# A change to a kernel

A Trainium2 kernel in raw Bass. Each change is traced through the code before it is run; then its result is given, and at the end why.

## The inputs

The reference program's inputs, by name, type and shape:

~~~text
x: float32 [32, 128, 128]
ctx_1024: float32 [32, 128, 128]
g_xattn: float32 [4]
g_ffn: float32 [4]
L0_xattn_Wq: float32 [128, 1024]
L0_xattn_bq: float32 [1024]
L0_xattn_Wk: float32 [128, 1024]
L0_xattn_bk: float32 [1024]
L0_xattn_Wv: float32 [128, 1024]
L0_xattn_bv: float32 [1024]
L0_xattn_Wo: float32 [1024, 128]
L0_xattn_bo: float32 [128]
L0_ffn_gate_w: float32 [8, 128]
L0_ffn_w1: float32 [8, 128, 128]
L0_ffn_b1: float32 [8, 128]
L0_ffn_w2: float32 [8, 128, 128]
L0_ffn_b2: float32 [8, 128]
L0_ffn_w3: float32 [8, 128, 128]
L0_ffn_b3: float32 [8, 128]
L0_ffn_sw1: float32 [256, 128]
L0_ffn_sw2: float32 [256, 128]
L0_ffn_sw3: float32 [128, 256]
L1_xattn_igate_kernel: float32 [384, 4]
L1_xattn_igate_bias: float32 [4]
L1_xattn_fgate_kernel: float32 [384, 4]
L1_xattn_fgate_bias: float32 [4]
L1_xattn_rms_scale: float32 [32]
L1_ffn_gate_w: float32 [8, 128]
L1_ffn_lb_bias: float32 [8]
L1_ffn_expert_gate_w: float32 [8, 64, 128]
L1_ffn_expert_up_w: float32 [8, 64, 128]
L1_ffn_expert_down_w: float32 [8, 128, 64]
L1_ffn_shared_gate_w: float32 [128, 128]
L1_ffn_shared_up_w: float32 [128, 128]
L1_ffn_shared_down_w: float32 [128, 128]
L2_xattn_ln_m_g: float32 [128]
L2_xattn_ln_m_b: float32 [128]
L2_xattn_ln_l_g: float32 [128]
L2_xattn_ln_l_b: float32 [128]
L2_xattn_Wq: float32 [128, 1024]
L2_xattn_Wkv: float32 [128, 2048]
L2_xattn_Wout: float32 [1024, 128]
L2_ffn_router_w: float32 [8, 128]
L2_ffn_router_b: float32 [8]
L2_ffn_fc1_w: float32 [8, 512, 128]
L2_ffn_fc1_b: float32 [8, 512]
L2_ffn_fc2_w: float32 [8, 128, 512]
L2_ffn_fc2_b: float32 [8, 128]
L2_ffn_layer_scale: float32 [8, 128]
L3_xattn_Wq: float32 [128, 128]
L3_xattn_Wk: float32 [128, 128]
L3_ffn_ln1_weight: float32 [128]
L3_ffn_ln1_bias: float32 [128]
L3_ffn_ln2_weight: float32 [128]
L3_ffn_ln2_bias: float32 [128]
L3_ffn_qkv_weight: float32 [192, 128]
L3_ffn_proj_weight: float32 [128, 128]
L3_ffn_router_weight: float32 [128, 8]
L3_ffn_moe_w1: float32 [8, 128, 256]
L3_ffn_moe_w2: float32 [8, 256, 128]
~~~

## The kernel

This version passes the check below. Parts that the changes do not touch are left out, as marked.

~~~python
from contextlib import ExitStack
import numpy as np
import concourse.bass as bass
from concourse import mybir
F32 = mybir.dt.float32
BF16 = mybir.dt.bfloat16
ALU = mybir.AluOpType
ACT = mybir.ActivationFunctionType
AX = mybir.AxisListType
ds = bass.ds
P = 128
NB = 32
# ... lines 13 to 16 left out
BANK = 512
LN_EPS = 1e-5
class Chain:
    def __init__(self, eng, sem, base=0):
        self.eng, self.sem, self.base, self.n = eng, sem, base, 0
    def __call__(self, ins):
        ins.then_inc(self.sem, 1)
        self.n += 1
        self.eng.wait_ge(self.sem, self.base + self.n)
    def steps(self, n):
        assert self.n == n, (self.n, n)
def wait_apart(eng, sem):
    eng.sem_inc(sem, 1)
def per_row(ap, n):
    return ap.unsqueeze(2).to_broadcast([ap.shape[0], ap.shape[1], n])
# ... lines 32 to 65 left out
class Fetched:
# ... lines 67 to 72 left out
    def start(self, eng):
        self.started = True
        for tile, src in self.loads:
            eng.dma_start(tile, src).then_inc(self.arrived, 16)
    def wait(self, eng):
        eng.wait_ge(self.arrived, 16 * len(self.loads))
# ... lines 79 to 470 left out
def l0_attention(nc, k):
    H, DK = 16, 64
    C = H * DK // P
    SC = 1.0 / DK ** 0.5
    BODY, LAST_LAG = 2, 2
    LOOPS = (NB - 1 - LAST_LAG) // BODY
    with ExitStack() as ctx:
# ... lines 478 to 484 left out
        probs = [s.sb(f"probs{i}", [P, H, P]) for i in two]
# ... lines 486 to 488 left out
        nm = s.sb("nm", [P, H])
        sums, inv = ([s.sb(f"{n}{i}", [P, H]) for i in two] for n in ("sums", "inv"))
        score = [s.ps(f"score{i}", [P, BANK]) for i in range(4)]
# ... lines 492 to 502 left out
        def wait(eng, sem, q, per_tile, value):
            n = q * (BODY * per_tile) + value
            if not isinstance(q, int) or n >= 1:
                eng.wait_ge(sem, n)
        def schedule(eng, steps):
            def run(q, c):
                for step, behind in steps:
                    if not isinstance(q, int) or 0 <= q * BODY + c - behind < NB:
                        step(q, c - behind)
            for c in range(-1, LAST_LAG):
                run(0, c)
            with eng.Fori(0, LOOPS) as q:
                for c in range(LAST_LAG, LAST_LAG + BODY):
                    run(q, c)
            for c in range(LAST_LAG, NB + LAST_LAG - LOOPS * BODY):
                run(LOOPS, c)
        def tile(q, c):
            return (q * BODY + c) % NB
        with nc.Block() as block:
# ... lines 522 to 530 left out
            def _(pe):
# ... lines 532 to 552 left out
                def scores(q, c):
                    wait(pe, q_ready, q, 2, 2 * (c + 1))
                    wait(pe, k_ready, q, 2, 2 * (c + 1))
                    wait(pe, probs_done, q, H, H * c)
# ... lines 557 to 563 left out
                def apply(half):
                    def run(q, c):
                        if half == 0:
                            wait(pe, probs_done, q, H, H * (c + 1))
# ... lines 568 to 588 left out
            def _(act):
                w.wait(act)
                def exps(half):
                    def run(q, c):
                        for g in (2 * half, 2 * half + 1):
                            wait(act, nm_ready, q, 4, 4 * c + g + 1)
                            for h, chunk, i, p0 in heads(g):
                                act.activation(probs[c % 2][:, h, :], score[g][:, i * P:(i + 1) * P], ACT.Exp,
                                               bias=nm[:, h:h + 1], accum_out=sums[c % 2][:, h:h + 1]
                                               ).then_inc(probs_done, 1)
# ... lines 599 to 628 left out
            def _(dve):
# ... lines 630 to 632 left out
                def maxima(half):
                    def run(q, c):
                        for g in (2 * half, 2 * half + 1):
                            first = 8 * half + g % 2
                            wait(dve, s_mm, q, 4, 4 * c + g + 1)
                            dve.tensor_reduce(nm[:, first:first + 7:2], score[g][:, :].rearrange("p (h n) -> p h n", h=4),
                                              AX.X, ALU.max, negate=True).then_inc(nm_ready, 1)
# ... lines 640 to 655 left out
                def invert(q, c):
                    wait(dve, probs_done, q, H, H * (c + 1))
# ... lines 658 to 665 left out
                def measure(q, c):
# ... lines 667 to 681 left out
def l0_route(nc, k):
    with ExitStack() as ctx:
        s = Space(nc, ctx, "l0r", k)
        p, work, eq, mask = (s.sb(n, [P, NB, E]) for n in ("p", "work", "eq", "mask"))
# ... lines 686 to 692 left out
        with nc.Block() as block:
# ... lines 694 to 701 left out
            def _(dve):
                link = Chain(dve, chain)
                link(dve.tensor_reduce(red[:, :], k.logits[:, :, :], AX.X, ALU.max))
                dve.tensor_tensor(p[:, :, :], k.logits[:, :, :], per_row(red[:, :], E), ALU.subtract).then_inc(shifted, 1)
# ... lines 706 to 728 left out
def l0_mixture(nc, k):
# ... lines 730 to 733 left out
    with ExitStack() as ctx:
# ... lines 735 to 743 left out
        (xs_ready, h_mm, x3_mm, x2_mm, y_mm, silu_done, x3_ready, shared_ready, x2_out, masked, summed, y_used) = (
            s.sem(n) for n in ("xs_ready", "h_mm", "x3_mm", "x2_mm", "y_mm", "silu_done", "x3_ready", "shared_ready",
                               "x2_out", "masked", "summed", "y_used"))
# ... lines 747 to 750 left out
        with nc.Block() as block:
            zero_last_stage(block, k)
            @block.sync
            def _(sp):
                sp.wait_ge(k.code_out, 32)
                for g in range(NG):
                    i = g % 2
                    if g >= 2:
                        sp.wait_ge(xs_ready, (g - 1) * E)
                        sp.wait_ge(masked, (g - 1) * E)
# ... lines 761 to 765 left out
            def _(pool):
# ... lines 767 to 773 left out
                def add(g, e):
                    m = g * E + e
                    pool.wait_ge(masked, m + 1)
# ... lines 777 to 789 left out
            def _(pe):
# ... lines 791 to 797 left out
                def first(n):
# ... lines 799 to 865 left out
            def _(dve):
# ... lines 867 to 889 left out
                def mask(g, e):
                    dve.wait_ge(x2_out, out_of(g, e) + 1)
                    dve.scalar_tensor_tensor(out=z[e % 2][:, :], in0=code[g % 2][:, e, :], scalar=0.0, in1=z[e % 2][:, :],
                                             op0=ALU.is_ge, op1=ALU.mult).then_inc(masked, 1)
# ... lines 894 to 899 left out
                def measure(g):
# ... lines 901 to 923 left out
def l1_gates(nc, k):
    NH = 4
    with ExitStack() as ctx:
# ... lines 927 to 931 left out
        ig, fg, size, low, cum, a, top, neg, em = (s.sb(n, [P, P]) for n in (
# ... lines 933 to 945 left out
        with nc.Block() as block:
# ... lines 947 to 992 left out
            def _(act):
# ... lines 994 to 1008 left out
                act.activation(em[:, :], top[:, :], ACT.Exp, scale=-1.0).then_inc(ready, 1)
# ... lines 1010 to 1012 left out
            def _(dve):
# ... lines 1014 to 1060 left out
                dve.tensor_tensor(top[:, :], top[:, :], cum[:, :], ALU.add).then_inc(ready, 1)
# ... lines 1062 to 1068 left out
def l1_attention(nc, k):
# ... lines 1070 to 1072 left out
    with ExitStack() as ctx:
# ... lines 1074 to 1098 left out
        def wait_kept(eng, job):
            t, n = job // 4, job % 4
            if n == 1:
                eng.wait_ge(dve_kept, t + 1)
            else:
                eng.wait_ge(act_kept, 3 * t + max(n, 1))
        def wait_slot(eng, job):
            if job >= SLOTS:
                eng.wait_ge(kept_out[job % SLOTS], 16 * (job // SLOTS))
        def x_pair(b):
            return k.x[:, 2 * b:2 * b + 2, :].rearrange("p t (h d) -> p (t h) d", h=NH)
        with nc.Block() as block:
# ... lines 1111 to 1134 left out
            def _(pool):
# ... lines 1136 to 1141 left out
                def mask(b):
                    pool.wait_ge(m_loaded[b % RING], 16 * (b // RING + 1))
                    pool.tensor_tensor(shift[b % RING][:, :, :], shift[b % RING][:, :, :], per_group(future[:, :], 2), ALU.add
                                       ).then_inc(m_masked, 1)
# ... lines 1146 to 1148 left out
                def take_v(g):
# ... lines 1150 to 1242 left out
            def _(dve):
# ... lines 1244 to 1287 left out
                def measure(b):
# ... lines 1289 to 1309 left out
def l1_route(nc, k):
    with ExitStack() as ctx:
        s = Space(nc, ctx, "l1r", k)
        rows = s.sb("rows", [E, NB * P])
        p, rest, eq, mask = (s.sb(n, [P, NB, E]) for n in ("p", "rest", "eq", "mask"))
# ... lines 1315 to 1324 left out
        with nc.Block() as block:
            zero_last_stage(block, k)
            @block.sync
            def _(sp):
                for half in range(2):
                    cols = slice(half * NB // 2 * P, (half + 1) * NB // 2 * P)
# ... lines 1331 to 1342 left out
            def _(dve):
# ... lines 1344 to 1348 left out
                dve.tensor_tensor(mask[:, :, :], sel[0][:, :, :], sel[1][:, :, :], ALU.add).then_inc(mask_ready, 1)
# ... lines 1350 to 1353 left out
                link(dve.tensor_tensor(p[:, :, :], p[:, :, :], mask[:, :, :], ALU.mult))
                link(dve.tensor_tensor(p[:, :, :], p[:, :, :], per_row(red[:, :], E), ALU.mult))
                link(dve.tensor_reduce(part[:, 0, :], p[:, :, :].rearrange("p t e -> p e t"), AX.X, ALU.add))
                link(dve.tensor_reduce(part[:, 1, :], mask[:, :, :].rearrange("p t e -> p e t"), AX.X, ALU.add))
# ... lines 1358 to 1368 left out
            def _(pe):
                def turn(g):
                    if g >= TURNS:
                        pe.wait_ge(act_used if g % 2 else used, (g - TURNS) // 2 + 1)
                    for j in range(G4):
                        ins = pe.transpose(turned_ps[g % TURNS][0:E, j * P:(j + 1) * P], mask[:, g * G4 + j, :], k.ident[:, :])
# ... lines 1375 to 1383 left out
def l1_mixture(nc, k):
    PAIRS, NC, RING = E // 2, E // 2 + 1, 4
    with ExitStack() as ctx:
# ... lines 1387 to 1401 left out
        (scaled, next_scaled, g_mm, u_mm, y_mm, silu_done, masked, multiplied, y_used) = (
            s.sem(n) for n in ("scaled", "next_scaled", "g_mm", "u_mm", "y_mm", "silu_done", "masked", "multiplied", "y_used"))
        with nc.Block() as block:
            zero_last_stage(block, k)
            @block.sync
            def _(sp):
                def load(i):
                    g, c = i // PAIRS, i % PAIRS
                    if i >= RING:
                        sp.wait_ge(masked, i - RING + 1)
# ... lines 1412 to 1424 left out
            def _(pool):
# ... lines 1426 to 1429 left out
                for g in range(NG):
                    for c in range(PAIRS):
# ... lines 1432 to 1434 left out
                        pool.tensor_tensor(gate[n % 3][:, :], gate[n % 3][:, :], chosen[i % RING][:, :], ALU.mult
                                           ).then_inc(masked, 1)
# ... lines 1437 to 1509 left out
            def _(dve):
                w.wait(dve)
                for e in range(E):
                    rows = slice(64 * (e % 2), 64 * (e % 2) + 64)
# ... lines 1514 to 1537 left out
                for g in range(NG):
                    for c in range(NC):
                        n = g * NC + c
                        dve.wait_ge(u_mm, n + 1)
                        if c < PAIRS:
                            dve.wait_ge(masked, g * PAIRS + c + 1)
# ... lines 1544 to 1559 left out
def l2_attention(nc, k):
    H, DK, KV = 16, 64, 2 * P
    H8, Q4 = 8, 4
    SC = DK ** -0.5
    ROUNDS = NB * H // H8
    BODY, FIRST, LAST_LAG = 2, 4, 2
    LOOPS = (ROUNDS - 1 - FIRST) // BODY
    TILE = 1 / BODY
    two = range(2)
    with ExitStack() as ctx:
# ... lines 1570 to 1575 left out
        probs = [[s.sb(f"probs{i}{a}", [P, Q4, KV]) for a in two] for i in two]
        pT = [[s.sb(f"pT{a}{j}", [P, Q4, P]) for j in two] for a in two]
# ... lines 1578 to 1580 left out
        nm, sums, inv = ([[s.sb(f"{n}{i}{a}", [P, 2, 2]) for a in two] for i in two] for n in ("nm", "sums", "inv"))
# ... lines 1582 to 1584 left out
        (k_mm, q_mm, p_mm, v_mm, y_mm, s_mm, av_mm, k_ready, q_ready, p0_ready, p1_ready, v_ready, x_done,
         nm_ready, probs_done, inv_ready, scaled, t_ready, o_ready) = (s.sem(n) for n in (
             "k_mm", "q_mm", "p_mm", "v_mm", "y_mm", "s_mm", "av_mm", "k_ready", "q_ready", "p0_ready", "p1_ready",
             "v_ready", "x_done", "nm_ready", "probs_done", "inv_ready", "scaled", "t_ready", "o_ready"))
        def wait(eng, sem, q, per_round, value, most=None):
            n = q * int(BODY * per_round) + value
            if isinstance(q, int) and most is not None:
                n = min(n, most)
            if not isinstance(q, int) or n >= 1:
                eng.wait_ge(sem, n)
        def schedule(eng, steps):
            def run(q, c):
                for step, behind in steps:
                    if not isinstance(q, int) or 0 <= q * BODY + c - behind < ROUNDS:
                        step(q, c - behind)
            for c in range(-2, FIRST):
                run(0, c)
            with eng.Fori(0, LOOPS) as q:
                for c in range(FIRST, FIRST + BODY):
                    run(q, c)
            for c in range(FIRST, ROUNDS + LAST_LAG - LOOPS * BODY):
                run(LOOPS, c)
        def last(q, c):
            return isinstance(q, int) and q * BODY + c + 2 >= ROUNDS
        def part(step, a):
            return lambda q, c: step(q, c, a)
# ... lines 1611 to 1614 left out
        with nc.Block() as block:
            zero_last_stage(block, k)
            @block.sync
            def _(sp):
# ... lines 1619 to 1627 left out
                schedule(sp, [(load_keys, -2), (load_values, 0)])
            @block.gpsimd
            def _(pool):
                def scale(q, c, a):
                    wait(pool, inv_ready, q, 2, 2 * c + a + 1)
                    p = probs[c % 2][a]
                    pool.tensor_tensor(p[:, :, :], p[:, :, :],
                                       per_row(inv[c % 2][a][:, :, :].rearrange("p i o -> p (i o)"), KV), ALU.mult
# ... lines 1636 to 1640 left out
                schedule(pool, [(place_tile, 1), (part(scale, 0), 0), (part(scale, 1), 0)])
            @block.tensor
            def _(pe):
                w.wait(pe)
                def scores(q, c):
# ... lines 1646 to 1648 left out
                    for a in two:
                        wait(pe, probs_done, q, H8, H8 * (c - 1) + 4 * (a + 1))
                        for i in two:
                            for odd in two:
                                rows = slice(DK * odd, DK * odd + DK)
# ... lines 1654 to 1657 left out
                def apply(q, c):
# ... lines 1659 to 1663 left out
                    for a in two:
                        for i in two:
                            for j in two:
                                for odd in two:
                                    at = (2 * a + i) * P
                                    ins = pe.matmul(av_ps[DK * odd:DK * odd + DK, at:at + P], v[c % 2][:, j, Q4 * a + 2 * i + odd, :],
# ... lines 1670 to 1688 left out
                def turn_probs(q, c, a):
                    wait(pe, scaled, q, 2, 2 * c + a + 1)
                    for j in two:
# ... lines 1692 to 1699 left out
                        for h in range(Q4):
                            ins = pe.transpose(side[j][:, h * P:(h + 1) * P], probs[c % 2][a][:, h, j * P:(j + 1) * P],
                                               k.ident[:, :])
                        ins.then_inc(p_mm, 1)
                def values(q, c, a):
# ... lines 1705 to 1712 left out
                    at = DK * (H8 * (c % 2) + Q4 * a)
                    pe.matmul(side[2][:, 0:Q4 * DK], own_t[:, :], wv[:, at:at + Q4 * DK], start=True, stop=True
                              ).then_inc(v_mm, 1)
                def output(q, c):
                    wait(pe, o_ready, q, 1, c + 1)
                    wait(pe, p0_ready, q, 2, 2 * (c + 2), most=2 * ROUNDS)
                    if isinstance(q, int) and q * BODY + c == ROUNDS - 1:
# ... lines 1720 to 1724 left out
                schedule(pe, [(scores, 0), (apply, 2), (part(keys, 0), -1), (queries, -1), (part(keys, 1), -1),
# ... lines 1726 to 1728 left out
            def _(act):
                def exps(a, odd):
                    def run(q, c):
                        wait(act, nm_ready, q, 4, 4 * c + 2 * a + odd + 1)
                        wait(act, p_mm, q, 4, 4 * (c - 2) + 2 * (a + 1))
                        for i in two:
                            act.activation(probs[c % 2][a][:, 2 * i + odd, :], s_ps[a][odd][:, i * KV:(i + 1) * KV], ACT.Exp,
                                           bias=nm[c % 2][a][:, i, odd:odd + 1],
                                           accum_out=sums[c % 2][a][:, i, odd:odd + 1]).then_inc(probs_done, 1)
# ... lines 1738 to 1743 left out
                def take_p(q, c, a):
                    wait(act, p_mm, q, 4, 4 * c + 2 * a + 1)
                    wait(act, av_mm, q, 1, c)
                    act.activation(pT[a][0][:, :, :], side[0][:, :].rearrange("p (h s) -> p h s", h=Q4), ACT.Copy
# ... lines 1748 to 1753 left out
                schedule(act, [(exps(0, 0), 0), (exps(0, 1), 0), (take_output, 2), (part(take_keys, 0), -1), (exps(1, 0), 0),
                               (part(take_keys, 1), -1), (part(take_p, 0), 1), (exps(1, 1), 0), (part(take_p, 1), 1)])
            @block.vector
            def _(dve):
                def maxima(q, c):
                    for a in two:
                        for odd in two:
                            wait(dve, s_mm, q, 4, 4 * c + 2 * a + odd + 1)
                            dve.tensor_reduce(nm[c % 2][a][:, :, odd:odd + 1].rearrange("p i o -> p (i o)"),
                                              s_ps[a][odd][:, :].rearrange("p (i s) -> p i s", i=2),
                                              AX.X, ALU.max, negate=True).then_inc(nm_ready, 1)
# ... lines 1765 to 1769 left out
                def take_p(q, c, a):
                    wait(dve, p_mm, q, 4, 4 * c + 2 * a + 2)
                    wait(dve, av_mm, q, 1, c)
                    dve.tensor_copy(pT[a][1][:, :, :], side[1][:, :].rearrange("p (h s) -> p h s", h=Q4)
                                    ).then_inc(p1_ready, 1)
                def take_values(q, c, a):
                    wait(dve, v_mm, q, 2, 2 * c + a + 1)
                    wait(dve, av_mm, q, 1, c - 1)
                    dve.tensor_copy(v[c % 2][:, 1, Q4 * a:Q4 * a + Q4, :].rearrange("p h d -> p (h d)"), side[2][:, 0:Q4 * DK]
                                    ).then_inc(v_ready, 1)
                def invert(q, c, a):
                    wait(dve, probs_done, q, H8, H8 * c + 4 * (a + 1))
# ... lines 1782 to 1788 left out
                def measure(q, c):
# ... lines 1790 to 1793 left out
                schedule(dve, [(maxima, 0), (take_queries, -1), (part(invert, 0), 0), (part(take_p, 0), 1),
                               (part(take_values, 0), 1), (part(take_p, 1), 1), (part(take_values, 1), 1),
                               (part(invert, 1), 0), (add_output, 2), (measure, 2)])
def last_mixture(nc, k, name, gate, capacity, w):
    with ExitStack() as ctx:
# ... lines 1799 to 1815 left out
        with nc.Block() as block:
            zero_last_stage(block, k)
            @block.sync
            def _(sp):
                for g in range(NG):
                    tiles = slice(g * G4, (g + 1) * G4)
# ... lines 1822 to 1833 left out
            def _(pe):
                w.wait(pe)
                def hide(g, u):
                    e = u % E
                    for i in range(CH):
                        if u or not isinstance(g, int) or g:
# ... lines 1840 to 1842 left out
                def output(g, u):
                    pe.wait_ge(act_done, (g * E + u + 1) * CH)
                    if u >= OB or not isinstance(g, int) or g:
# ... lines 1846 to 1871 left out
            def _(act):
# ... lines 1873 to 1875 left out
                def activate(g, u):
                    if u >= 2 or not isinstance(g, int) or g:
# ... lines 1878 to 1887 left out
            def _(dve):
                link = Chain(dve, chain)
                link(dve.tensor_reduce(red[:, :], k.logits[:, :, :], AX.X, ALU.max))
                dve.tensor_tensor(p[:, :, :], k.logits[:, :, :], per_row(red[:, :], E), ALU.subtract).then_inc(shifted, 1)
# ... lines 1892 to 1894 left out
                link(dve.tensor_tensor(p[:, :, :], p[:, :, :], per_row(red[:, :], E), ALU.mult))
# ... lines 1896 to 1901 left out
                for i in range(2):
                    link(dve.tensor_tensor(eq[:, :, :] if i else rest[:, :, :], sel[i][:, :, :], per_row(best[i][:, :], E),
# ... lines 1904 to 1919 left out
                def add(g, u):
                    dve.wait_ge(o_mm, g * E + u + 1)
                    if u or not isinstance(g, int) or g:
# ... lines 1923 to 1933 left out
def l3_attention(nc, k):
    H, DA, ROUNDS = 16, 8, 4
    Q4, NQ = 4, 4
    SC = DA ** -0.5
    BODY = 4
    LAST_LAG = 3
    AHEAD = 4
    FIRST = BODY
    LOOPS = (NB - AHEAD - FIRST) // BODY
# ... lines 1943 to 1948 left out
    with ExitStack() as ctx:
# ... lines 1950 to 1955 left out
        v = [s.sb(f"v{i}", [P, H, DA + 1]) for i in range(4)]
        qT, kT = s.sb("qT", [P, P]), [s.sb(f"kT{i}", [P, Q4, P]) for i in two]
        score = [s.sb(f"score{i}", [P, H, P]) for i in range(4)]
        work = s.sb("work", [P, H, P])
        top = [s.sb(f"top{i}", [P, ROUNDS, H, 8]) for i in two]
        nm = [s.sb(f"nm{i}", [P, H]) for i in two]
        probs = [s.sb(f"probs{i}", [P, H, P]) for i in two]
        above = s.sb("above", [P, Q4, P])
        pT = [s.sb(f"pT{i}", [P, Q4, P]) for i in two]
        inv = s.sb("inv", [P, H])
        o_norm = s.sb("o_norm", [P, H, DA])
# ... lines 1967 to 1983 left out
        p, rest, eq = (spare(score[3], i * NE, NB, E) for i in range(3))
        sel = [spare(score[3], (3 + i) * NE, NB, E) for i in two]
        best = [spare(score[3], 5 * NE + i * NB, NB) for i in two]
        red = spare(score[3], 5 * NE + 2 * NB, NB)
        queued, carry, total, until = (spare(work, 2 * i * NE, *shape) for i, shape in enumerate((
            (2, NB, E), (E, LQ), (E, LQ), (E, LQ))))
        place = spare(score[2], 0, E, LQ)
# ... lines 1991 to 1996 left out
        o_ps = ov_ps[:, 0:H * (DA + 1)].rearrange("p (h d) -> p h d", h=H)
        k_loaded, v_loaded = ([s.sem(f"{n}_loaded{i}") for i in two] for n in "kv")
        (filled, v_ready, q_mm, q_ready, s_mm, s_ready, found, nm_ready, probs_done, compared,
         masked, p_mm, p_ready, av_mm, inv_ready, o_ready, x_done) = (s.sem(n) for n in (
             "filled", "v_ready", "q_mm", "q_ready", "s_mm", "s_ready", "found", "nm_ready",
             "probs_done", "compared", "masked", "p_mm", "p_ready", "av_mm", "inv_ready", "o_ready", "x_done"))
        (chain, carry_made, shifted, exped, queue_ready, counted, routed) = (s.sem(n) for n in (
            "chain", "carry_made", "shifted", "exped", "queue_ready", "counted", "routed"))
        (summed, h_mm, act_done, o_mm, y_ready, x_added, w_staged, wT_mm, wT_ready, bias_mm, bias_ready,
         base_step, measured, norm_step, norm_done, turned, cols_ready) = (s.sem(n) for n in (
             "summed", "h_mm", "act_done", "o_mm", "y_ready", "x_added", "w_staged", "wT_mm", "wT_ready",
             "bias_mm", "bias_ready", "base_step", "measured", "norm_step", "norm_done", "turned", "cols_ready"))
        FINDS = (2 * ROUNDS - 1) * H
        BASE_STEPS, NORM_STEPS = 3, 10
        def wait(eng, sem, q, per_element, value):
            n = q * int(BODY * per_element) + value
            if not isinstance(q, int) or n >= 1:
                eng.wait_ge(sem, n)
        def schedule(eng, steps, loops=LOOPS, first=-AHEAD):
            def run(q, c):
                for step, behind in steps:
                    if not isinstance(q, int) or 0 <= q * BODY + c - behind < NB:
                        step(q, c - behind)
            for c in range(first, FIRST):
                run(0, c)
            if loops:
                with eng.Fori(0, loops) as q:
                    for c in range(FIRST, FIRST + BODY):
                        run(q, c)
            for c in range(FIRST, NB + LAST_LAG - loops * BODY):
                run(loops, c)
# ... lines 2028 to 2035 left out
        def in_group(step, at):
            return lambda q, u: step(q, u // GT) if u % GT == at else None
        def output_bank(u, x):
            return early_ps if (u, x) == (0, 1) else o2_ps
        def for_part(step, n):
            return lambda q, c: step(q, c, n)
        with nc.Block() as block:
            zero_last_stage(block, k)
            @block.sync
            def _(sp):
                def load(q, c):
                    i = c % 2
                    wait(sp, s_mm, q, NQ, NQ * (c - 1))
# ... lines 2049 to 2053 left out
                schedule(sp, [(load, -2)])
                sp.wait_ge(o_mm, PARTS * NB)
                k.l3f_w.start(sp)
            @block.gpsimd
            def _(pool):
                pool.memset(carry[:, :, :], 1.0).then_inc(carry_made, 1)
                pool.wait_ge(carry_made, 1)
                pool.memset(carry[:, :, 0:1], 0.0).then_inc(carry_made, 1)
                for t in v:
                    pool.memset(t[:, :, :], 1.0).then_inc(filled, 1)
                pool.wait_ge(filled, 4)
                def negate_max(q, c):
                    wait(pool, found, q, FINDS, FINDS * (c + 1))
                    wait(pool, probs_done, q, H, H * (c - 1))
                    pool.tensor_scalar(nm[c % 2][:, :], top[c % 2][:, 0, :, 0:1].rearrange("p h o -> p (h o)"), -1.0,
                                       None, ALU.mult).then_inc(nm_ready, 1)
                def take_v(q, c):
                    wait(pool, v_loaded[c % 2], q, 8, 16 * (c // 2 + 1))
                    wait(pool, av_mm, q, NQ, NQ * (c - 3))
                    pool.tensor_scalar(v[c % 4][:, :, 0:DA], v_raw[c % 2][:, :].rearrange("p (h d) -> p h d", h=H),
                                       k.tg[:, 3:4], None, ALU.mult).then_inc(v_ready, 1)
                def mask(q, c):
                    for n in range(NQ):
# ... lines 2077 to 2087 stand in the diff
                                           ).then_inc(masked, 1)
                def add_attention(q, c):
                    wait(pool, o_ready, q, 1, c + 1)
                    xt = k.x[:, ds(tile(q, c), 1), :].rearrange("p o d -> p (o d)")
                    pool.tensor_tensor(xt, xt, o_norm[:, :, :].rearrange("p h d -> p (h d)"), ALU.add
                                       ).then_inc(x_done, 1)
                def stage_weights(q, g):
# ... lines 2095 to 2122 left out
                def norm_scale(q, g):
# ... lines 2124 to 2138 left out
                                       ).then_inc(norm_step, 1)
                    done(4)
                    pool.tensor_tensor(dif[:, :], dif[:, :], dif[:, :], ALU.mult).then_inc(norm_step, 1)
                    done(7)
                    pool.tensor_tensor(spread[:, :], spread[:, :], dif[:, :], ALU.add).then_inc(norm_step, 1)
                    done(8)
                    pool.tensor_tensor(rstd[:, :], spread[:, :], k.neg_half[:, 0:GT], ALU.pow).then_inc(norm_step, 1)
                    done(9)
                    pool.tensor_tensor(shift[:, :], mean[:, :], rstd[:, :], ALU.mult).then_inc(norm_step, 1)
                schedule(pool, [(negate_max, 1), (in_group(norm_scale, 1), 2 - AHEAD), (take_v, -1), (mask, 1),
                                (add_experts, 1 - AHEAD), (in_group(add_base, 1), -AHEAD),
                                (in_group(stage_weights, 0), -AHEAD), (add_attention, 3)], loops=0)
            @block.tensor
            def _(pe):
                w.wait(pe)
                wf.wait(pe)
                def queries(q, c):
                    wait(pe, s_ready, q, NQ, NQ * c)
                    wait(pe, q_ready, q, 1, c)
                    wait(pe, cols_ready, q, GROUP, c // GT + 1)
                    pe.matmul(q_ps, wq[:, :], k.cols[:, ds(tile(q, c) * P, P)], start=True, stop=True
                              ).then_inc(q_mm, 1)
                def scores(q, c, n):
# ... lines 2162 to 2164 left out
                    for i in two:
                        rows = slice(32 * (n + i), 32 * (n + i) + 32)
                        wait(pe, s_ready, q, NQ, NQ * c + n + i - 1)
                        pe.matmul(s_ps[i][:, :], qT[rows, :], kT[c % 2][rows, :, :].rearrange("p r s -> p (r s)"),
                                  start=True, stop=True).then_inc(s_mm, 1)
                def turn_probs(q, c, n):
                    wait(pe, masked, q, NQ, NQ * c + n + 1)
                    wait(pe, p_ready, q, NQ, NQ * c + n)
                    for i in range(Q4):
                        ins = pe.transpose(p_ps[:, i * P:(i + 1) * P], probs[c % 2][:, Q4 * n + i, :], k.ident[:, :])
                    ins.then_inc(p_mm, 1)
                def apply(q, c, n):
                    wait(pe, p_ready, q, NQ, NQ * c + n + 1)
# ... lines 2178 to 2180 left out
                    for i in range(Q4):
                        h = Q4 * n + i
# ... lines 2183 to 2216 left out
                def turn_rows(q, g):
                    wait(pe, norm_done, q, GROUP, g + 1)
                    wait(pe, bias_ready, q, GROUP, g + 1)
                    if not isinstance(q, int) or q * (BODY // GT) + g + 2 <= NGT:
# ... lines 2221 to 2236 left out
                schedule(pe, [(for_part(output, 0), 1 - AHEAD), (for_part(hide, 0), -AHEAD), (for_part(hide, 1), -AHEAD),
                              (for_part(output, 1), 1 - AHEAD), (for_part(turn_probs, 0), 2),
                              (in_group(turn_rows, 1), 2 - AHEAD),
                              (for_part(hide, 2), -AHEAD), (for_part(hide, 3), -AHEAD), (for_part(apply, 0), 2),
                              (for_part(turn_probs, 1), 2), (queries, -1), (for_part(hide, 4), -AHEAD),
                              (for_part(hide, 5), -AHEAD), (for_part(apply, 1), 2), (for_part(turn_probs, 2), 2),
                              (for_part(scores, 0), -1), (for_part(hide, 6), -AHEAD), (for_part(hide, 7), -AHEAD),
                              (in_group(bias_rows, 1), -AHEAD),
                              (for_part(apply, 2), 2), (for_part(turn_probs, 3), 2), (in_group(turn_weights, 0), -AHEAD),
                              (for_part(apply, 3), 2), (for_part(scores, 2), -1)], first=2 - AHEAD)
            @block.scalar
            def _(act):
# ... lines 2249 to 2255 left out
                def take_p(q, c, n):
                    wait(act, p_mm, q, NQ, NQ * c + n + 1)
                    wait(act, av_mm, q, NQ, NQ * c + n - 1)
                    act.activation(pT[n % 2][:, :, :], p_ps[:, :].rearrange("p (h s) -> p h s", h=Q4), ACT.Copy
                                   ).then_inc(p_ready, 1)
                def take_y(q, u, x):
                    wait(act, o_mm, q, PARTS, PARTS * u + x + 1)
                    wait(act, x_added, q, ADDS, ADDS * (u - 1) + 2 * (x + 1))
                    if u % GT == 0:
                        wait(act, w_staged, q, GROUP, u // GT + 1)
                    for n in range(2 * GT):
                        e = expert(u, 2 * x + n // GT)
                        ins = act.activation(y[x][:, n, :], output_bank(u, x)[:, n * D:(n + 1) * D], ACT.Copy,
                                             scale=w_stage[u // GT % 2][:, n % GT, e:e + 1])
                    ins.then_inc(y_ready, 1)
                def exps(q, c, n):
                    if n == 0:
                        wait(act, nm_ready, q, 1, c + 1)
                        wait(act, p_mm, q, NQ, NQ * (c - 1))
                    for h in range(Q4 * n, Q4 * n + Q4):
                        ins = act.activation(probs[c % 2][:, h, :], score[c % 4][:, h, :], ACT.Exp,
                                             bias=nm[c % 2][:, h:h + 1]).then_inc(probs_done, 1)
                def take_queries(q, c):
                    wait(act, q_mm, q, 1, c + 1)
                    wait(act, s_mm, q, NQ, NQ * c)
                    act.activation(qT[:, :], q_ps, ACT.Copy).then_inc(q_ready, 1)
                def take_scores(q, c, n):
                    wait(act, compared, q, NQ, NQ * (c - 3))
                    for i in two:
                        wait(act, s_mm, q, NQ, NQ * c + n + i + 1)
                        act.activation(score[c % 4][:, Q4 * (n + i):Q4 * (n + i) + Q4, :],
                                       s_ps[i][:, :].rearrange("p (r s) -> p r s", r=Q4), ACT.Copy, scale=SC
# ... lines 2288 to 2297 left out
                def take_weights(q, g):
# ... lines 2299 to 2319 left out
                take_weights(0, 0)
                take_bias(0, 0)
                schedule(act, [(for_part(exps, 0), 1), (for_part(exps, 1), 1), (for_part(take_y, 0), 1 - AHEAD),
                               (for_part(exps, 2), 1), (for_part(exps, 3), 1),
                               (in_group(norm_rows, 1), 2 - AHEAD), (for_part(gelu, 0), -AHEAD), (for_part(gelu, 1), -AHEAD),
                               (for_part(take_p, 0), 2), (for_part(take_y, 1), 1 - AHEAD),
                               (in_group(take_cols, 1), 2 - AHEAD),
                               (for_part(gelu, 2), -AHEAD), (for_part(gelu, 3), -AHEAD), (for_part(take_p, 1), 2),
                               (take_queries, -1), (for_part(gelu, 4), -AHEAD), (for_part(gelu, 5), -AHEAD),
                               (for_part(take_p, 2), 2), (for_part(take_scores, 0), -1), (for_part(gelu, 6), -AHEAD),
                               (for_part(gelu, 7), -AHEAD), (in_group(take_bias, 1), -AHEAD),
                               (for_part(take_p, 3), 2), (in_group(take_weights, 0), -AHEAD), (for_part(take_scores, 2), -1)], first=2 - AHEAD)
            @block.vector
            def _(dve):
                w.wait(dve)
                wf.wait(dve)
                link = Chain(dve, chain)
                link(dve.tensor_tensor(k.logits[:, :, :], k.logits[:, :, :], per_group(router_bias, NB), ALU.add))
                link(dve.tensor_reduce(red, k.logits[:, :, :], AX.X, ALU.max))
                dve.tensor_tensor(p, k.logits[:, :, :], per_row(red, E), ALU.subtract).then_inc(shifted, 1)
                dve.wait_ge(exped, 1)
                link(dve.tensor_reduce(red, p, AX.X, ALU.add))
                link(dve.reciprocal(red, red))
                link(dve.tensor_tensor(p, p, per_row(red, E), ALU.mult))
# ... lines 2344 to 2355 left out
                for i in two:
                    dve.tensor_tensor(queued[:, i, :, :], sel[i], per_row(chosen[:, i, :], E), ALU.mult).then_inc(queue_ready, 1)
# ... lines 2358 to 2372 left out
                for i in two:
                    dve.tensor_tensor(sel[i], sel[i], per_row(best[i], E), ALU.mult).then_inc(chain, 1)
                link.n += 2
                dve.wait_ge(chain, link.n)
                link(dve.tensor_tensor(sel[0], sel[0], sel[1], ALU.add))
                dve.tensor_scalar(k.weight[:, :, :], sel[0], k.tg[:, 6:7], None, ALU.mult).then_inc(routed, 1)
                dve.wait_ge(routed, 1)
                dve.tensor_reduce(w_sum[:, :], k.weight[:, :, :], AX.X, ALU.add).then_inc(summed, 1)
                def cutoffs(q, c, half):
                    t = top[c % 2]
                    n = FINDS // 2 * half
                    first = H // 2 * half
                    if half == 0:
                        wait(dve, masked, q, NQ, NQ * (c - 1))
                        wait(dve, nm_ready, q, 1, c - 1)
                    wait(dve, s_ready, q, NQ, NQ * c + first // Q4 + 2)
                    for step in range(2 * ROUNDS - 1):
                        for h in range(first, first + H // 2):
                            src = score[c % 4][:, h, :] if step < 2 else work[:, h, :]
                            if h % Q4 == 0:
                                wait(dve, found, q, FINDS, FINDS * c + n - Q4)
                            if step % 2 == 0:
                                ins = dve.max(t[:, step // 2, h, :], src)
                            else:
                                ins = dve.match_replace(work[:, h, :], t[:, step // 2, h, :], src, LOWEST)
                            ins.then_inc(found, 1)
                            n += 1
                def divide(q, c):
                    wait(dve, av_mm, q, NQ, NQ * (c + 1))
                    wait(dve, x_done, q, 1, c)
                    dve.reciprocal(inv[:, :], o_ps[:, :, DA:DA + 1].rearrange("p h o -> p (h o)")).then_inc(inv_ready, 1)
                    wait(dve, inv_ready, q, 1, c + 1)
                    dve.tensor_tensor(o_norm[:, :, :], o_ps[:, :, 0:DA], per_row(inv[:, :], DA), ALU.mult
                                      ).then_inc(o_ready, 1)
                def measure(q, g):
                    wait(dve, x_added, q, ADDS, ADDS * GT * (g + 1))
                    wait(dve, norm_step, q, NORM_STEPS * GROUP, NORM_STEPS * g)
                    for j in range(GT):
                        xt = k.x[:, ds(first_tile(q, g) + j, 1), :].rearrange("p o d -> p (o d)")
                        dve.bn_stats(stats[:, j, :], xt).then_inc(measured, 1)
                schedule(dve, [(divide, 3), (for_part(cutoffs, 0), 0), (for_part(cutoffs, 1), 0),
                               (in_group(measure, 1), 1 - AHEAD)], loops=0)
def l3_block_attention(nc, k):
    H, GK, R, HD, S, PJ = 16, 4, 4, 8, NB, 4
    SC = HD ** -0.5
    BODY = 4
    with ExitStack() as ctx:
        s = Space(nc, ctx, "l3b", k)
        w = k.l3b_w
        wq, wk, wv, proj, head_of = w.wq, w.wk, w.wv, w.proj, w.head_of
        two = range(2)
# ... lines 2424 to 2431 left out
        score = [s.sb(f"score{i}", [P, H, S]) for i in two]
        mx = [s.sb(f"mx{i}", [P, H]) for i in two]
        inv = s.sb("inv", [P, GK, R])
        pT = s.sb("pT", [P, GK, P])
        ao, aoT = s.sb("ao", [P, H, HD]), s.sb("aoT", [P, P])
# ... lines 2437 to 2451 left out
        def wait(eng, sem, q, per_n, value):
            n = q * (BODY * per_n) + value
            if not isinstance(q, int) or n >= 1:
                eng.wait_ge(sem, n)
        def schedule(eng, steps, between=None):
            for c in range(-2, BODY):
                for step, behind in steps:
                    if c - behind >= 0:
                        step(0, c - behind)
            with eng.Fori(0, NN // BODY - 1) as q:
                for c in range(BODY, 2 * BODY):
                    for step, behind in steps:
                        step(q, c - behind)
            if between is not None:
                between()
            for c in range(BODY, 2 * BODY):
                for step, behind in steps:
                    if c - behind < BODY:
                        step(NN // BODY - 1, c - behind)
        def first_position(q, c):
            return ((q * BODY + c) % NN) * PJ
        with nc.Block() as block:
            zero_last_stage(block, k)
            @block.sync
            def _(sp):
# ... lines 2477 to 2483 left out
                def take_back(first, last):
                    sp.dma_start(k.attended[first * PJ:last * PJ, :, :],
                                 k.block_out[:, first * PJ:last * PJ, :].rearrange("s t d -> t s d")).then_inc(att_in, 16)
# ... lines 2487 to 2489 left out
                schedule(sp, [(store, 2)], take_most)
# ... lines 2491 to 2494 left out
            def _(pool):
# ... lines 2496 to 2498 left out
                pool.affine_select(out=own_head[:, :], in_=own_head[:, :], compare_op=ALU.is_ge, fill=0.0,
                                   base=0, pattern=[[-S, R]], channel_multiplier=1).then_inc(made, 1)
                pool.wait_ge(made, 1)
                pool.affine_select(out=own_head[:, :], in_=own_head[:, :], compare_op=ALU.is_ge, fill=0.0,
# ... lines 2503 to 2507 left out
                for j in range(PJ):
                    pool.wait_ge(made, 3 + j)
                    part = causal[S * j:S * j + S, :, :].rearrange("p g (r t) -> p (g r) t", r=R)
                    pool.affine_select(out=part, in_=part, compare_op=ALU.is_ge, fill=-3e38,
                                       base=0, pattern=[[0, H], [-1, S]], channel_multiplier=1).then_inc(made, 1)
# ... lines 2513 to 2524 left out
                def shift(q, c):
                    t = score[c % 2]
                    wait(pool, maxed, q, 1, c + 1)
                    pool.tensor_tensor(t[:, :, :], t[:, :, :], per_row(mx[c % 2][:, :], S), ALU.subtract
                                       ).then_inc(shifted, 1)
                schedule(pool, [(gather, -2), (shift, 0)])
            @block.tensor
            def _(pe):
# ... lines 2533 to 2547 left out
                def scores(q, c):
# ... lines 2549 to 2553 left out
                    for j in range(PJ):
                        for g in range(GK):
                            rows = slice(32 * g, 32 * g + 32)
# ... lines 2557 to 2559 left out
                def turn_probs(q, c):
                    wait(pe, exped, q, 1, c + 1)
                    wait(pe, p_ready, q, 1, c)
                    for g in range(GK):
                        ins = pe.transpose(p_ps[:, g * P:(g + 1) * P],
                                           score[c % 2][:, g * R:(g + 1) * R, :].rearrange("p r t -> p (r t)"), k.ident[:, :])
# ... lines 2566 to 2578 left out
                def output(q, c):
                    wait(pe, aoT_ready, q, 1, c + 1)
                    wait(pe, y_ready, q, 1, c)
                    wait(pe, s_out, q, 1, min(c + 3, NN - BODY * q) if isinstance(q, int) else c + 3)
                    wait_apart(pe, k.waited_pe)
                    pe.matmul(y_ps, aoT[:, :], proj[:, :], start=True, stop=True).then_inc(y_mm, 1)
                schedule(pe, [(scores, 0), (project, -1), (turn_out, 2), (turn_probs, 1), (values, -1), (output, 2), (apply, 1)])
            @block.scalar
            def _(act):
                def exps(q, c):
                    wait(act, shifted, q, 1, c + 1)
                    act.activation(score[c % 2][:, :, :], score[c % 2][:, :, :], ACT.Exp).then_inc(exped, 1)
                def take_p(q, c):
# ... lines 2592 to 2607 left out
                schedule(act, [(take_q, -1), (take_turned, 2), (take_p, 1), (take_out, 2), (exps, 0)])
            @block.vector
            def _(dve):
                dve.wait_ge(made, 3 + PJ + 4)
                w.wait(dve)
                def take_k(q, c):
                    wait(dve, q_ready, q, 1, c + 1)
                    wait(dve, s_mm, q, 1, c - 1)
                    dve.tensor_tensor(kT[c % 2][:, :, :], per_group(k_ps, R), per_row(head_of[:, :], P), ALU.mult
                                      ).then_inc(k_ready, 1)
                def take_v(q, c):
# ... lines 2619 to 2623 left out
                def soften(q, c):
                    t = score[c % 2]
# ... lines 2626 to 2631 left out
                def divide(q, c):
# ... lines 2633 to 2639 left out
                schedule(dve, [(soften, 0), (take_k, -1), (take_v, -1), (divide, 1)])
def program(nc, d, out, first=0, last=99):
    with ExitStack() as ctx:
# ... lines 2643 to 2684 left out
        for layer in layers[first:last]:
# ... lines 2686 to 2765 left out
~~~

## The check

Each version is built for the chip and then run in the instruction-level simulator with its race detector on. The run must end, and the outputs must be finite and agree with the reference within bounds. A version can fail by a data race, a semaphore race, a deadlock, NaN or inf, wrong values, a read of memory that it has not written, or a refusal by the build. The simulator fills memory that was never written with NaN and refuses most reads of bytes that still belong to an earlier tile. The race detector takes semaphore waits and drains, with what follows from them, as order. Queue order serves between TensorE's matmuls and transposes, except in the row-tile case below; on another engine it does not order a compute instruction's write after an earlier compute instruction's read, whatever the distance. It also counts as data races, when nothing orders them, two engines on one PSUM bank and 32-partition quadrant, reads included; two matmuls from different row tiles of one tiling mode into one bank and quadrant; and two Pool instructions in which different Q7 cores both read or both write the same 16 partitions, the cores being counted from each operand's start partition. A wait on an engine's compute instruction covers its earlier compute instructions. Most reads of SBUF or PSUM bytes last written under another tensor's name are refused, padding included.

## Change 1, to the kernel above

~~~diff
--- before.py
+++ after.py
@@ -2077,11 +2077,9 @@
                         hs = slice(Q4 * n, Q4 * n + Q4)
                         wait(pool, found, q, FINDS, FINDS * (c + 1))
                         wait(pool, masked, q, NQ, NQ * c + n)
-                        for i in range(Q4):
-                            h = Q4 * n + i
-                            ins = pool.tensor_scalar(above[:, i, :], score[c % 4][:, h, :],
-                                                     top[c % 2][:, ROUNDS - 1, h, 7:8], None, ALU.is_ge)
-                        ins.then_inc(compared, 1)
+                        cutoff = top[c % 2][:, ROUNDS - 1, hs, 7:8].rearrange("p h o -> p (h o)")
+                        pool.tensor_tensor(above[:, :, :], score[c % 4][:, hs, :], per_row(cutoff, P), ALU.is_ge
+                                           ).then_inc(compared, 1)
                         wait(pool, compared, q, NQ, NQ * c + n + 1)
                         wait(pool, probs_done, q, H, H * c + Q4 * n + Q4)
                         pool.tensor_tensor(probs[c % 2][:, hs, :], probs[c % 2][:, hs, :], above[:, :, :], ALU.mult
~~~

### Trace

1. The diff has one hunk, in `mask` of `l3_attention` on the Pool queue. Four `pool.tensor_scalar` compares per `n`, each on one head with a `[P, 1]` pointer scalar, become one `pool.tensor_tensor` over `[P, 4, 128]`. Its second input is `per_row(cutoff, P)`, where `cutoff = top[c % 2][:, ROUNDS - 1, hs, 7:8].rearrange("p h o -> p (h o)")`. It touches `above`, `score[c % 4]`, `top[c % 2]` and the semaphore `compared`. No wait is removed.

2. Shapes. `top[i]` is `[P, ROUNDS, H, 8]` with ROUNDS = 4 and H = 16. Indexing `[:, 3, hs, 7:8]` with `hs = slice(4n, 4n + 4)` gives `[128, 4, 1]`, with steps 8 and 1 along the partition. Can (h o) merge? The o dimension has size 1, so the result is `[128, 4]` with step 8. The same form stands in `negate_max`, `top[c % 2][:, 0, :, 0:1].rearrange("p h o -> p (h o)")`, with the same strides. `per_row` then does `unsqueeze(2).to_broadcast([128, 4, 128])`, giving steps [8, 4], [0, 128]. `score[c % 4][:, hs, :]` is `[128, 4, 128]` and `above` is `[P, Q4, P]`, so all three agree.

3. Values. The old compare was score[h, s] >= top[3, h, 7], with the tensor as left operand. The new one has in0 = score, in1 = cutoff and op `is_ge`, so the order is unchanged. For n = 0, row i reads head i; for n = 3, heads 12 to 15, element offsets (3*16 + 12)*8 + 7 = 487 to 511, the last element of the 512-element row. No access leaves the buffer. The result is 1.0 or 0.0 as before. If `score` and `top` differ in dtype, each input is converted to fp32 for the ordinary elementwise path, so the comparison still holds; their default dtype is behind the omitted helper.

4. Legality. Is `is_ge` accepted as a `tensor_tensor` op on Pool? Printed Pool instructions use `tensor_tensor` with ADD, SUBTRACT, MULT and even `ALU.pow`, and `scalar_tensor_tensor` on DVE takes `is_ge` as op0. No printed `tensor_tensor` has `is_ge` with a Pool target. The Trainium skill's GPSIMD page describes the generic chunk-loop `tensor_tensor` and names no comparison ban. A broadcast in1 on Pool is already present in `scale` of `l2_attention` and `shift` of `l3_block_attention`. All operands are SBUF tensors, so the ban on PSUM for this engine is not met.

5. Semaphore count. Before, only the fourth compare incremented `compared`; now the sole instruction does, so there is still one per n and four per c. At c = 0, n = 0 the wait is for 1; at c = 5, n = 2 it is 4*5 + 2 + 1 = 23; at c = 31, n = 3 it is 128. `take_scores` waits for `NQ * (c - 3)`: for tile 4 that is 4, all compares of tile 0, before `score[0]` is overwritten. The count remains right.

6. Inputs ready? `wait(pool, found, ..., FINDS * (c + 1))` with FINDS = 7*16 = 112 covers all maxima of tile c, including the last `dve.max(t[:, 3, h, :], src)`. At c = 0 that is 112. The cutoffs waited on `s_ready` before reading score, so that DVE order also places ACT's score writes before the Pool read.

7. Write after read on `above`. At n = 1 the compare overwrites what the n = 0 multiply read. `wait(pool, masked, ..., NQ * c + n)` requires 1, which the n = 0 multiply delivers. At c = 1, n = 0 it requires 4, all of tile 0. The multiply after the compare waits on `compared`, which now covers all 512 elements directly.

8. Reuse of `top[c % 2]`. Tile c + 2 starts with `wait(dve, masked, ..., NQ * ((c + 2) - 1))` = 4(c + 1), so every multiply of tile c is complete, and each such multiply follows its compare's completion. For c = 0, tile 2 waits for masked 4. The compare's read of `top` is therefore ordered before the overwrite.

9. Q7 cores and partitions. All three operands span 128 partitions from partition 0 by the printed `[P, ...]` slices, so core k stays on its own 16. Does the shared port matter? It can delay DVE, but delay alone alters neither order nor values. The Vector quadrant hazard concerns Vector instructions only.

10. Weighing: the riskiest new access is the strided broadcast read of `top`, closed on entry by the `found` wait at 112(c + 1) and on exit by `wait(dve, masked, q, NQ, NQ * (c - 1))`. Counts and shapes close. The residual doubt is acceptance of `is_ge` in a Pool `tensor_tensor`, for which no printed line speaks against. The forecast is a pass.

Verdict before the run: it passes the check (chance of passing: 80 in 100).

### Result

The version was refused by the build.

~~~text
AssertionError: tensor_tensor on nc.gpsimd: is_ge with in0 dt.float32, in1 dt.float32 and out dt.float32 has no Pool-engine datapath: with a floating-point out the Pool engine runs only pow, or add, subtract and mult on floating-point inputs (neuron-cc: NCC_IBIR766 "the Pool engine only supports pow/add/subtract/mult for float TensorTensor", or NCC_IXCG966 / NCC_IXCG083 when in0 is a 32- or 64-bit integer); use nc.vector.tensor_tensor
  line 2146, in _: schedule(pool, [(negate_max, 1), (in_group(norm_scale, 1), 2 - AHEAD), (take_v, -1), (mask, 1),
  line 2021, in schedule: run(0, c)
  line 2019, in run: step(q, c - behind)
  line 2081, in mask: pool.tensor_tensor(above[:, :, :], score[c % 4][:, hs, :], per_row(cutoff, P), ALU.is_ge
~~~

## Trying a fix

Step 4 of the trace raised this doubt and settled it wrongly. The message refuses `is_ge` in the Pool `tensor_tensor` at line 2081, with dt.float32 operands and result; such a form has only pow, add, subtract and mult. A repair needs the broadcast operand in one of those, and the comparison in a `tensor_scalar`.

~~~diff
--- before.py
+++ after.py
@@ -2079,6 +2079,8 @@
                         wait(pool, masked, q, NQ, NQ * c + n)
                         cutoff = top[c % 2][:, ROUNDS - 1, hs, 7:8].rearrange("p h o -> p (h o)")
-                        pool.tensor_tensor(above[:, :, :], score[c % 4][:, hs, :], per_row(cutoff, P), ALU.is_ge
-                                           ).then_inc(compared, 1)
+                        pool.tensor_tensor(above[:, :, :], score[c % 4][:, hs, :], per_row(cutoff, P), ALU.subtract
+                                           ).then_inc(filled, 1)
+                        wait(pool, filled, q, NQ, 4 + NQ * c + n + 1)
+                        pool.tensor_scalar(above[:, :, :], above[:, :, :], 0.0, None, ALU.is_ge).then_inc(compared, 1)
                         wait(pool, compared, q, NQ, NQ * c + n + 1)
                         wait(pool, probs_done, q, H, H * c + Q4 * n + Q4)
~~~

Subtract is permitted, and `tensor_scalar` with `is_ge` stood on Pool before. For finite scores the sign of the difference gives the same 1.0 or 0.0. `filled` stands at 4 after the memsets, so the wait asks for 5 first and 132 last; `compared` keeps one step per `n`. The risk is a left-out use of `filled`, or scores of infinity, whose difference would be NaN. Both look unlikely, and no buffer or semaphore is added. Chance of passing: 88 in 100.

The patched version passed the check.

The pass confirms that subtract is accepted in the Pool `tensor_tensor` and that the result stays within bounds; the patched version was not run on a chip. It cures the fault and gives up a part of the change: the comparison for each `n` now takes two Pool instructions with a wait between them, where the change wanted one. The words "A repair needs" above were too strong: the message itself names `nc.vector.tensor_tensor`, and the four `tensor_scalar` compares of the kernel before the change also pass. That no left-out line is upset by the further counts of `filled` was a guess, and the run bears it out. No other printed line needs the same repair.

## Why change 1 failed

The deciding rule comes from the build: on the Pool engine a `tensor_tensor` with floating-point inputs and a floating-point out runs pow, add, subtract and mult, and nothing else. Before the change, the comparison went through `pool.tensor_scalar` with a `[P, 1]` pointer scalar, another instruction, which the build accepts with `ALU.is_ge` on this engine. No semaphore value or shape plays a part.

On a chip. The build refuses this version, so no program exists and nothing reaches a chip.

The trace in hindsight. Step 4 went wrong. It asked the right question, "Is `is_ge` accepted as a `tensor_tensor` op on Pool?", but step 10 forecast a pass because no printed line spoke against it. Its evidence did not carry that: the `scalar_tensor_tensor` with `is_ge` is another instruction and runs on the Vector queue. The operations that step 4 listed from the printed Pool calls, ADD, SUBTRACT, MULT and `ALU.pow`, are exactly the four that the build allows. The comparisons printed on Pool go through `tensor_scalar` or through `affine_select`'s `compare_op`. That pattern was a warning rather than proof.

The counts, shapes, offsets and orderings in steps 2, 3 and 5 to 8 recount correctly, but they have no bearing on the refusal. The patched version rests on them: it keeps the broadcast read of `top` and one increment of `compared` per `n`.

To carry over. Before giving a Pool `tensor_tensor` an operation, as when `tensor_scalar` calls are merged into one, check the operation with the input and output dtypes against what that instruction runs on that engine: with a floating-point out, the message allows pow, or add, subtract and mult on floating-point inputs, and no `is_ge`.
